# A change to a kernel

A Trainium2 kernel in raw Bass. Each change is traced through the code before it is run; then its result is given, and at the end why.

## The inputs

From the reference program:

~~~python
kernel_name = 'mk_vit_tower_d1_tok_img1024_r4_432049'
~~~

The reference program's inputs, by name, type and shape:

~~~text
x: float32 [4, 512, 256, 4]
L0_tok_weight: float32 [256, 4]
L0_tok_weighted_sum: float32 [256, 256]
L0_attn_scale1: float32 [256]
L0_attn_scale2: float32 [256]
L0_attn_gamma: float32 [256]
L0_attn_qkv_w: float32 [768, 256]
L0_attn_proj_w: float32 [256, 256]
L0_attn_proj_b: float32 [256]
L0_attn_conv1_w: float32 [512, 256]
L0_attn_conv1_b: float32 [512]
L0_attn_conv2_w: float32 [256, 512]
L0_attn_conv2_b: float32 [256]
L0_ffn_w_freq_real: float32 [256, 256]
L0_ffn_w_freq_imag: float32 [256, 256]
L0_ffn_bias: float32 [256]
~~~

## The kernel

This version passes the check below. Parts that the changes do not touch are left out, as marked.

~~~python
from contextlib import ExitStack
import concourse.bass as bass
from concourse import mybir
F32 = mybir.dt.float32
F32R = mybir.dt.float32r
ALU = mybir.AluOpType
ACT = mybir.ActivationFunctionType
P = 128
B = 4
T = 512
TT = T // P
C = 256
CH = C // P
D = 4
HID = 512
HT = HID // P
# ... lines 17 to 21 left out
V_SCALE1, V_SCALE2, V_GAMMA, V_PROJB, V_CONV2B, V_FFNB, V_CONV1B, V_END = 0, 2, 4, 6, 8, 10, 12, 16
TOK_BANK = 0
MEAN1_BANK, STAT_BANK, RNORM_BANK, RSTD_BANK = 2, 3, 4, 5
DFT_U_BANK, DFT_V_BANK = 6, 7
# ... lines 26 to 36 stand in the diff
    with ExitStack() as ctx:
        def sb(name, shape, dt=F32):
            return ctx.enter_context(nc.sbuf_tensor(name, shape, dt))
        def sem(name):
            return ctx.enter_context(nc.semaphore(name))
        x_ring = sb("x_ring", [P, D, CH * T])
        xhi_ring = sb("xhi_ring", [P, D, CH * T], F32R)
        xlo_ring = sb("xlo_ring", [P, D, CH * T], F32R)
        late = x_ring[:, :, :].rearrange("p a n -> p (a n)")
        g = late[:, 0:HT * T].rearrange("p (j n) -> p j n", j=HT)
        sq2 = late[:, HT * T:(HT + CH) * T].rearrange("p (c n) -> p c n", c=CH)
        xn2 = late[:, (HT + CH) * T:(HT + 2 * CH) * T].rearrange("p (c n) -> p c n", c=CH)
        ghi = xhi_ring[:, :, :].rearrange("p a n -> p (a n)").rearrange("p (r j n) -> p r j n", r=2, j=HT)
        glo = xlo_ring[:, :, :].rearrange("p a n -> p (a n)").rearrange("p (r j n) -> p r j n", r=2, j=HT)
        wtok = sb("wtok", [P, D, CH * C])
        wtok_hi = sb("wtok_hi", [P, D, CH * C], F32R)
        wtok_lo = sb("wtok_lo", [P, D, CH * C], F32R)
        stage = wtok[:, :, :].rearrange("p a n -> p (a n)")
        q = wtok[:, :, :].rearrange("p a n -> p (a n)").rearrange("p (r c n) -> p r c n", r=2, c=CH)
        qz_hi = wtok_hi[:, :, :].rearrange("p a n -> p (a n)").rearrange("p (r c n) -> p r c n", r=2, c=CH)
        qz_lo = wtok_lo[:, :, :].rearrange("p a n -> p (a n)").rearrange("p (r c n) -> p r c n", r=2, c=CH)
# ... lines 58 to 65 left out
        xn_hi = sb("xn_hi", [P, B, CH, T], F32R)
        xn_lo = sb("xn_lo", [P, B, CH, T], F32R)
        hsum = sb("hsum", [P, T])
        ws_sb = hsum
        hc = sb("hc", [P, CH, T])
# ... lines 71 to 77 left out
        c2_hi = sb("c2_hi", [P, HT, C], F32R)
# ... lines 79 to 81 left out
        vecs = sb("vecs", [P, V_END])
# ... lines 83 to 85 left out
        mean_w = sb("mean_w", [P, P])
        ones = sb("ones", [P, 1])
        headmask = sb("headmask", [P, P])
        kv_masked = sb("kv_masked", [P, CH, P])
        kvt = sb("kvt", [P, CH, P])
        rstd = sb("rstd", [P, T])
        neg_b_sb = rstd[:].rearrange("p (c n) -> p c n", c=CH)
        row_sum = sb("row_sum", [P, 2, CH])
        row_mean = sb("row_mean", [P, 2, CH])
        ksum_masked = sb("ksum_masked", [P, CH, HPH])
        g_hi = sb("g_hi", [P, CH, C], F32R)
        g_lo = sb("g_lo", [P, CH, C], F32R)
# ... lines 98 to 106 left out
        ps = ctx.enter_context(nc.psum_tensor("ps", [P, 8, T], F32))
        def tok(t, b):
            return t[:, :, b * T:(b + 1) * T]
        x_in = [sem(f"x_in{s}") for s in range(D)]
        w_rest_in = sem("w_rest_in")
        ws_in, w_in, vec_in, qkv_in, proj_in, c1_in, c2_in, dft_in = (
            sem(n) for n in ("ws_in", "w_in", "vec_in", "qkv_in", "proj_in", "c1_in", "c2_in", "dft_in"))
        out_sent = sem("out_sent")
        v_ones, kvt_done, kvt_ready, sqsum1_ready, sqsum2_ready, sqsum3_ready, rstd_ready, scaled = (
            sem(n) for n in ("v_ones", "kvt_done", "kvt_ready", "sqsum1_ready", "sqsum2_ready", "sqsum3_ready",
                             "rstd_ready", "scaled"))
        consts_ready, id_zeroed, mask_step, gains_ready = (
            sem(n) for n in ("consts_ready", "id_zeroed", "mask_step", "gains_ready"))
        wtok_ready, wtok_hi_ready, wtok_lo_ready = sem("wtok_ready"), sem("wtok_hi_ready"), sem("wtok_lo_ready")
        xhi_ready, xlo_ready, tok_half0, tok_chunk, h_ready = (
            sem(n) for n in ("xhi_ready", "xlo_ready", "tok_half0", "tok_chunk", "h_ready"))
# ... lines 123 to 125 left out
        hsum1_ready, mean1_done, hc1_ready, sq1_ready, ss1_done, st1_ready, rn1_ready, bc1_done = (
            sem(n) for n in ("hsum1_ready", "mean1_done", "hc1_ready", "sq1_ready", "ss1_done", "st1_ready",
                             "rn1_ready", "bc1_done"))
        u_ready, xn_ready, ub_ready, xnhi_ready, xnlo_ready = (
            sem(n) for n in ("u_ready", "xn_ready", "ub_ready", "xnhi_ready", "xnlo_ready"))
        qkv_done, ksq_ready, qsq_ready, k_ready, q_ready, v_ready = (
            sem(n) for n in ("qkv_done", "ksq_ready", "qsq_ready", "k_ready", "q_ready", "v_ready"))
        kv_done, kvm_ready, den_done, den_ready, z_ready, zx_ready, zt_done = (
            sem(n) for n in ("kv_done", "kvm_ready", "den_done", "den_ready", "z_ready", "zx_ready", "zt_done"))
# ... lines 135 to 137 left out
        sq2_ready, ss2_done, st2_ready, rn2_ready, bc2_done, xn2_ready, xn2hi_ready, xn2lo_ready, hx_ready = (
            sem(n) for n in ("sq2_ready", "ss2_done", "st2_ready", "rn2_ready", "bc2_done", "xn2_ready",
                             "xn2hi_ready", "xn2lo_ready", "hx_ready"))
        c1_done, gelu_ready, gehi_ready, gelo_ready, c2_done, h1_ready = (
            sem(n) for n in ("c1_done", "gelu_ready", "gehi_ready", "gelo_ready", "c2_done", "h1_ready"))
        hsum3_ready, mean3_done, hc3_ready, sq3_ready, ss3_done, st3_ready, rn3_ready, bc3_done = (
            sem(n) for n in ("hsum3_ready", "mean3_done", "hc3_ready", "sq3_ready", "ss3_done", "st3_ready",
                             "rn3_ready", "bc3_done"))
        n_ready, nhi_ready, nlo_ready, ffn_done, out_ready = (
            sem(n) for n in ("n_ready", "nhi_ready", "nlo_ready", "ffn_done", "out_ready"))
        QKV, CONV1, CONV2 = range(3)
        block = ctx.enter_context(nc.Block())
        @block.sync
        def _(sp):
# ... lines 152 to 177 left out
            for b in range(B):
                for o in range(CH):
                    sp.wait_ge(out_ready, CH * b + o + 1)
                    sp.dma_start(out[o, :, b * T:(b + 1) * T], h[:, o, b * T:(b + 1) * T]).then_inc(out_sent, 16)
            sp.wait_ge(out_sent, 16 * CH * B)
        @block.tensor
        def _(pe):
# ... lines 185 to 188 left out
            def tok_mix(b, d):
                if b == 0:
                    pe.wait_ge(wtok_lo_ready, d + 1)
                pe.wait_ge(xlo_ready, D * b + d + 1)
                for o in range(CH):
                    if b >= 1 and d == 0:
                        pe.wait_ge(h_ready, CH * (b - 1) + o + 1)
                    for i in range(CH):
                        wc = slice(i * C + o * P, i * C + o * P + P)
                        mm = split_mm(ps[:, TOK_BANK + o, :], wtok_hi[:, d, wc], wtok_lo[:, d, wc],
                                      xhi_ring[:, d, i * T:(i + 1) * T], xlo_ring[:, d, i * T:(i + 1) * T],
                                      d == 0 and i == 0, d == D - 1 and i == CH - 1)
                    if d == D - 1 and o == 0:
                        mm.then_inc(tok_half0, 1)
                mm.then_inc(tok_chunk, 1)
            def mean(b, bank, ready, prev_used, done):
                pe.wait_ge(ready, b + 1)
                if b >= 1:
                    pe.wait_ge(prev_used, b)
                nc.tensor.matmul(ps[:, bank, :], mean_w[:], hsum[:], start=True, stop=True).then_inc(done, 1)
            def square_sums(b, squares, ready, col, done):
                pe.wait_ge(ready, b + 1)
                for t in range(TT):
                    mm = nc.tensor.matmul(ps[:, STAT_BANK, col + t:col + t + 1], squares[:, 0, t * P:(t + 1) * P],
                                          ones[:, 0:1], start=True, stop=True)
                mm.then_inc(done, 1)
            def broadcast(bank, per_token):
                for t in range(TT):
                    mm = nc.tensor.transpose(ps[:, bank, t * P:(t + 1) * P],
# ... lines 218 to 228 left out
            def bc2(b):
                pe.wait_ge(rn2_ready, b + 1)
# ... lines 231 to 237 stand in the diff
                broadcast(RSTD2_BANK, rn3[:]).then_inc(bc3_done, 1)
            def dft_uv(n):
                pe.wait_ge(negb_ready, 1)
                for m in range(CH):
                    for s, (a, f) in enumerate((((0, 0), (1, 1)), ((0, 1), (2, 0)))[n]):
                        src = freq_sb[:, a] if a < 2 else neg_b_sb
# ... lines 244 to 248 left out
            def dft_m():
                pe.wait_ge(uv_ready, 2)
                pe.wait_ge(hc1_ready, B)
# ... lines 252 to 258 left out
            def qkv(b, j):
                n = (TT + CH) * b + j
                bank = QKV_BANKS[n % 4]
# ... lines 262 to 289 left out
            def kv(b):
                pe.wait_ge(k_ready, b + 1)
                pe.wait_ge(v_ready, TT * (b + 1))
                if b == 0:
                    pe.wait_ge(mlo_ready, 1)
                    pe.wait_ge(v_ones, 2)
                else:
                    pe.wait_ge(glo_ready, b)
                r = b % 2
                for c in range(CH):
                    for t in range(TT):
                        mm = nc.tensor.matmul(ps[:, KV_BANK, c * (P + 1):(c + 1) * (P + 1)],
                                              k[:, r, t, c * P:(c + 1) * P], v[:, r, t, c, :],
                                              start=(t == 0), stop=(t == TT - 1))
                mm.then_inc(kv_done, 1)
            def kv_turn(b):
# ... lines 306 to 308 left out
                mm.then_inc(kvt_done, 1)
            def denominators(b):
                pe.wait_ge(kvm_ready, b + 1)
# ... lines 312 to 321 stand in the diff
                        mm = nc.tensor.matmul(ps[:, STAT_BANK, col:col + HPH], q[:, b % 2, c, t * P:(t + 1) * P],
                                              ksum_masked[:, c, :], start=True, stop=True)
                mm.then_inc(den_done, 1)
            def z_channels(b):
                pe.wait_ge(zx_ready, b + 1)
                if b == 0:
                    pe.wait_ge(xn_ready, B)
                    pe.wait_ge(u_ready, B)
# ... lines 330 to 336 left out
            def kv_proj(b):
                pe.wait_ge(kvt_ready, b + 1)
# ... lines 339 to 369 left out
            def conv2(b):
                if b == 0:
                    pe.wait_ge(wlo_ready, CONV2 + 1)
                for o in range(CH):
                    if b == 0:
                        pe.wait_ge(x1_ready, CH * (B - 1) + o + 1)
                    else:
                        pe.wait_ge(h1_ready, CH * (b - 1) + o + 1)
                    for j in range(HT):
                        if o == 0:
                            pe.wait_ge(gelo_ready, HT * b + j + 1)
                        cols = slice(o * P, (o + 1) * P)
                        mm = split_mm(ps[:, CONV2_BANK + o, :], c2_hi[:, j, cols], c2_lo[:, j, cols],
                                      ghi[:, b % 2, j, :], glo[:, b % 2, j, :], j == 0, j == HT - 1)
                    mm.then_inc(c2_done, 1)
            def ffn(b):
                pe.wait_ge(nlo_ready, b + 1)
                if b == 0:
                    pe.wait_ge(mlo_ready, 1)
                for o in range(CH):
                    if b == 0 and o == 0:
                        pe.wait_ge(xn2_ready, B)
                    elif b == 0:
                        pe.wait_ge(glo_ready, B)
                    else:
                        pe.wait_ge(scaled, CH * (b - 1) + o + 1)
                    for c in range(CH):
                        cols = slice(o * P, (o + 1) * P)
                        mm = split_mm(ps[:, FFN_BANKS[o], :], m_hi[:, c, cols], m_lo[:, c, cols],
                                      xn_hi[:, b, c, :], xn_lo[:, b, c, :], c == 0, c == CH - 1)
                    mm.then_inc(ffn_done, 1)
            def mean1(b):
                mean(b, MEAN1_BANK, hsum1_ready, hc1_ready, mean1_done)
            def ss1(b):
                if b >= 1:
# ... lines 405 to 415 stand in the diff
                if b == 0:
                    pe.wait_ge(v_ready, TT * B)
                mean(b, MEAN2_BANK, hsum3_ready, rstd_ready, mean3_done)
            def ss3(b):
                if b == 0:
                    pe.wait_ge(st2_ready, B)
                else:
                    pe.wait_ge(st3_ready, b)
                square_sums(b, sq, sqsum3_ready, SS3_COL, ss3_done)
            pe.wait_ge(consts_ready, 5)
            for b in range(B):
# ... lines 427 to 434 left out
                if b >= 1:
                    bc1(b - 1)
# ... lines 437 to 444 stand in the diff
            for j in range(2, TT + CH):
                qkv(0, j)
            for b in range(1, B):
# ... lines 448 to 453 stand in the diff
                if b >= 2:
                    attention(b - 2)
# ... lines 456 to 483 stand in the diff
            ss2(3)
            for j in range(HT):
                conv1(2, j)
            bc2(3)
            mean3(0)
            conv2(1)
# ... lines 490 to 492 left out
            ffn(0)
# ... lines 494 to 496 left out
            mean3(1)
            conv2(2)
# ... lines 499 to 510 stand in the diff
        @block.scalar
        def _(act):
            def copy(dst, src, done):
                nc.scalar.activation(dst, src, ACT.Copy).then_inc(done, 1)
# ... lines 515 to 517 left out
            def x_split(b, d):
                act.wait_ge(x_in[d], 16 * (b + 1))
                if b >= 1:
                    act.wait_ge(tok_chunk, D * (b - 1) + d + 1)
                copy(xhi_ring[:, d, :], x_ring[:, d, :], xhi_ready)
            def h_out(b):
                for o in range(CH):
                    if o == 0:
                        act.wait_ge(tok_half0, b + 1)
                    else:
                        act.wait_ge(tok_chunk, D * (b + 1))
                    copy(h[:, o, b * T:(b + 1) * T], ps[:, TOK_BANK + o, :], h_ready)
            def square1(b):
                act.wait_ge(hc1_ready, b + 1)
                if b >= 1:
                    act.wait_ge(ss1_done, b)
                nc.scalar.activation(sq[:], hc[:], ACT.Square).then_inc(sq1_ready, 1)
            def xn_split(b):
                act.wait_ge(xn_ready, b + 1)
                copy(xn_hi[:, b], hc[:], xnhi_ready)
            def weight_split(n, dst, src):
                act.wait_ge(wscaled, n + 1)
                copy(dst, src, whi_ready)
# ... lines 541 to 578 left out
            def square2(b):
                act.wait_ge(x1_ready, CH * (b + 1))
                if b >= 1:
                    act.wait_ge(ss2_done, b)
                nc.scalar.activation(sq2, tok(u, b), ACT.Square).then_inc(sq2_ready, 1)
            def xn2_split(b):
                act.wait_ge(xn2_ready, b + 1)
                copy(xn_hi[:, b], xn2, xn2hi_ready)
            def gelu(b, j):
                act.wait_ge(c1_done, HT * b + j + 1)
                if b >= 1:
                    act.wait_ge(gelo_ready, HT * (b - 1) + j + 1)
                nc.scalar.activation(g[:, j, :], ps[:, CONV1_BANK + (HT * b + j) % 2, :], ACT.Gelu,
                                     bias=vecs[:, V_CONV1B + j:V_CONV1B + j + 1]).then_inc(gelu_ready, 1)
            def gelu_hi(b, j):
                act.wait_ge(gelu_ready, HT * b + j + 1)
                if b >= 2:
                    act.wait_ge(c2_done, CH * (b - 1))
                copy(ghi[:, b % 2, j, :], g[:, j, :], gehi_ready)
            def square3(b):
                act.wait_ge(hc3_ready, b + 1)
                if b >= 1:
                    act.wait_ge(ss3_done, b)
                nc.scalar.activation(sq[:], hc[:], ACT.Square).then_inc(sq3_ready, 1)
            def h1_split(b):
                act.wait_ge(h1_ready, CH * (b + 1))
                copy(xn_hi[:, b], tok(h, b), nhi_ready)
            def rstd_out(b):
                act.wait_ge(bc3_done, b + 1)
                if b >= 1:
                    act.wait_ge(scaled, CH * b)
                copy(rstd[:], ps[:, RSTD2_BANK, :], rstd_ready)
            def m_split():
                act.wait_ge(m_done, 1)
                nc.scalar.activation(m_hi[:].rearrange("p c n -> p (c n)"), ps[:, DFT_M_BANK, :], ACT.Copy,
                                     scale=1.0 / C).then_inc(mhi_ready, 1)
            for d in range(D):
# ... lines 616 to 619 left out
            for b in range(B):
                h_out(b)
                if b + 1 < B:
# ... lines 623 to 633 stand in the diff
                    weight_split(QKV, qkv_hi[:].rearrange("p c n -> p (c n)"), stage[:, 0:CH * 3 * C])
                if b == 1:
                    weight_split(CONV1, c1_hi[:].rearrange("p c n -> p (c n)"), stage[:, 0:CH * HID])
                if b + 2 < B:
                    x_split(b + 2, 2)
# ... lines 639 to 685 stand in the diff
            xn2_split(3)
            square3(0)
            gelus(3, 0)
            h1_split(1)
            gelus(3, 1)
            rstd_out(0)
            gelus(3, 2, 3)
# ... lines 693 to 700 stand in the diff
        @block.gpsimd
        def _(pool):
            def constants():
                nc.gpsimd.memset(ones[:], 1.0).then_inc(consts_ready, 1)
                nc.gpsimd.memset(mean_w[:], 1.0 / C).then_inc(consts_ready, 1)
# ... lines 706 to 714 left out
                                        pattern=[[-DH, HPH], [0, DH]], channel_multiplier=1).then_inc(mask_step, 1)
# ... lines 716 to 721 stand in the diff
                                        ALU.mult).then_inc(gains_ready, 1)
                for n, col in enumerate((V_PROJB, V_CONV2B)):
                    nc.gpsimd.tensor_tensor(gbias[:, 2 * n:2 * n + 2], vecs[:, col:col + 2],
                                            vecs[:, V_GAMMA:V_GAMMA + 2], ALU.mult).then_inc(gains_ready, 1)
# ... lines 726 to 734 left out
            def weight_lo(n, dst, hi, src):
                pool.wait_ge(whi_ready, n + 1)
                nc.gpsimd.tensor_tensor(dst, src, hi.bitcast(F32), ALU.subtract).then_inc(wlo_ready, 1)
# ... lines 738 to 745 left out
            def u_bias(b):
                pool.wait_ge(u_ready, b + 1)
                for c in range(CH):
                    a = u[:, c, b * T:(b + 1) * T]
                    nc.gpsimd.tensor_scalar(a, a, gbias[:, c:c + 1], 1.0, ALU.add, ALU.mult).then_inc(ub_ready, 1)
            def xn_lo_split(b):
                pool.wait_ge(xnhi_ready, b + 1)
                nc.gpsimd.tensor_tensor(xn_lo[:, b], hc[:], xn_hi[:, b].bitcast(F32),
                                        ALU.subtract).then_inc(xnlo_ready, 1)
            def rn_pow(b, st, ready, rn, used, done):
                pool.wait_ge(ready, b + 1)
                if b >= 1:
                    pool.wait_ge(used, b)
                nc.gpsimd.tensor_tensor(rn[:], st[:], minus_half[:, 0:TT], ALU.pow).then_inc(done, 1)
            def hsum3(b):
                pool.wait_ge(h1_ready, CH * (b + 1))
                if b >= 1:
                    pool.wait_ge(mean3_done, b)
                nc.gpsimd.tensor_tensor(hsum[:], h[:, 0, b * T:(b + 1) * T], h[:, 1, b * T:(b + 1) * T],
                                        ALU.add).then_inc(hsum3_ready, 1)
            def square_sum(b, squares, ready, done):
                pool.wait_ge(ready, b + 1)
                nc.gpsimd.tensor_tensor(squares[:, 0, :], squares[:, 0, :], squares[:, 1, :], ALU.add).then_inc(done, 1)
            def rn2_pow(b):
                rn_pow(b, st2, st2_ready, rn2, bc2_done, rn2_ready)
# ... lines 771 to 782 stand in the diff
                    weight_lo(QKV, qkv_lo[:].rearrange("p c n -> p (c n)"), qkv_hi[:].rearrange("p c n -> p (c n)"),
                              stage[:, 0:CH * 3 * C])
# ... lines 785 to 796 left out
            for r in range(2):
                nc.gpsimd.memset(v[:, r, :, :, P:P + 1], 1.0).then_inc(v_ones, 1)
# ... lines 799 to 808 left out
        def _(dve):
            def wtok_build(d):
                if d == 1:
                    dve.wait_ge(w_rest_in, 16)
                for c in range(CH):
# ... lines 814 to 823 stand in the diff
                                        ALU.subtract).then_inc(xlo_ready, 1)
            def hsum1(b):
                dve.wait_ge(h_ready, CH * (b + 1))
                if b >= 1:
                    dve.wait_ge(mean1_done, b)
                nc.vector.tensor_tensor(hsum[:], h[:, 0, b * T:(b + 1) * T], h[:, 1, b * T:(b + 1) * T],
                                        ALU.add).then_inc(hsum1_ready, 1)
            def mean_bank(bank):
                return ps[:, bank:bank + 1, :].to_broadcast([P, CH, T])
            def center1(b):
                dve.wait_ge(mean1_done, b + 1)
                if b >= 1:
                    dve.wait_ge(xnlo_ready, b)
                nc.vector.tensor_tensor(hc[:], tok(h, b), mean_bank(MEAN1_BANK), ALU.subtract).then_inc(hc1_ready, 1)
            def stats1(b):
# ... lines 839 to 842 left out
                nc.vector.tensor_scalar(st1[:, TT:2 * TT], ps[:, STAT_BANK, SS1_COL:SS1_COL + TT], 1.0 / C, LN_EPS,
                                        ALU.mult, ALU.add).then_inc(st1_ready, 1)
            def normalize1(b):
                dve.wait_ge(sq1_ready, b + 1)
                dve.wait_ge(bc1_done, 2 * b + 2)
# ... lines 848 to 853 stand in the diff
            def uv_center(n):
# ... lines 855 to 860 left out
                nc.vector.tensor_scalar(row_mean[:, n], row_sum[:, n], 1.0 / C, None, ALU.mult).then_inc(uv_mean, 1)
                dve.wait_ge(uv_mean, n + 1)
                nc.vector.tensor_tensor(a, a, row_mean[:, n].unsqueeze(2).to_broadcast([P, CH, C]),
                                        ALU.subtract).then_inc(uv_ready, 1)
            def m_lo_split():
                dve.wait_ge(mhi_ready, 1)
                nc.vector.scalar_tensor_tensor(out=m_lo[:].rearrange("p c n -> p (c n)"), in0=ps[:, DFT_M_BANK, :],
                                               scalar=1.0 / C, in1=m_hi[:].rearrange("p c n -> p (c n)").bitcast(F32),
                                               op0=ALU.mult, op1=ALU.subtract).then_inc(mlo_ready, 1)
            def v_copy(b, t):
                dve.wait_ge(ksq_ready, TT * b + t + 1)
                if b >= 2:
                    dve.wait_ge(kv_done, b - 1)
                bank = QKV_BANKS[((TT + CH) * b + t) % 4]
                nc.vector.tensor_copy(v[:, b % 2, t, :, 0:P],
                                      ps[:, bank, C:2 * C].rearrange("p (c n) -> p c n", c=CH)).then_inc(v_ready, 1)
# ... lines 877 to 895 left out
            def reciprocals(b):
                dve.wait_ge(den_done, b + 1)
                nc.vector.tensor_scalar(den[:], ps[:, STAT_BANK, DEN_COL:DEN_COL + TT * CH * HPH], DEN_EPS, None,
                                        ALU.add).then_inc(den_ready, 1)
                dve.wait_ge(den_ready, b + 1)
                if b >= 1:
                    dve.wait_ge(zx_ready, b)
                nc.vector.reciprocal(z[:], den[:]).then_inc(z_ready, 1)
            def scale_q(b):
                dve.wait_ge(zt_done, b + 1)
                nc.vector.tensor_tensor(q[:, b % 2], q[:, b % 2], ps[:, Z_BANK:Z_BANK + CH, :],
                                        ALU.mult).then_inc(qz_ready, 1)
# ... lines 908 to 911 left out
            def g_lo_split(b):
                dve.wait_ge(ghi_ready, b + 1)
                nc.vector.tensor_tensor(g_lo[:].rearrange("p c n -> p (c n)"), ps[:, KV_BANK, :],
                                        g_hi[:].rearrange("p c n -> p (c n)").bitcast(F32),
                                        ALU.subtract).then_inc(glo_ready, 1)
            def x1(b):
                for o in range(CH):
                    dve.wait_ge(attn_done, CH * b + o + 1)
                    dve.wait_ge(ub_ready, CH * b + o + 1)
                    a = u[:, o, b * T:(b + 1) * T]
                    nc.vector.scalar_tensor_tensor(out=a, in0=ps[:, Z_BANK + o, :],
                                                   scalar=vecs[:, V_GAMMA + o:V_GAMMA + o + 1], in1=a,
                                                   op0=ALU.mult, op1=ALU.add).then_inc(x1_ready, 1)
            def stats2(b):
                dve.wait_ge(ss2_done, b + 1)
                if b >= 1:
                    dve.wait_ge(rn2_ready, b)
                nc.vector.tensor_copy(st2[:], ps[:, STAT_BANK, SS2_COL:SS2_COL + TT]).then_inc(st2_ready, 1)
            def normalize2(b):
                dve.wait_ge(bc2_done, b + 1)
                if b >= 1:
                    dve.wait_ge(xn2lo_ready, b)
                nc.vector.tensor_tensor(xn2, tok(u, b), mean_bank(RMS_BANK), ALU.mult).then_inc(xn2_ready, 1)
            def xn2_lo_split(b):
                dve.wait_ge(xn2hi_ready, b + 1)
                nc.vector.tensor_tensor(xn_lo[:, b], xn2, xn_hi[:, b].bitcast(F32), ALU.subtract).then_inc(xn2lo_ready, 1)
            def h_plus_x1(b):
                dve.wait_ge(x1_ready, CH * (b + 1))
                for o in range(CH):
                    cols = slice(b * T, (b + 1) * T)
                    nc.vector.scalar_tensor_tensor(out=h[:, o, cols], in0=u[:, o, cols], scalar=gbias[:, 2 + o:3 + o],
                                                   in1=h[:, o, cols], op0=ALU.add, op1=ALU.add).then_inc(hx_ready, 1)
            def gelu_split(b, j):
                dve.wait_ge(gehi_ready, HT * b + j + 1)
                nc.vector.tensor_tensor(glo[:, b % 2, j, :], g[:, j, :], ghi[:, b % 2, j, :].bitcast(F32),
                                        ALU.subtract).then_inc(gelo_ready, 1)
            def h1(b):
                for o in range(CH):
                    dve.wait_ge(c2_done, CH * b + o + 1)
                    dve.wait_ge(hx_ready, CH * b + o + 1)
                    a = h[:, o, b * T:(b + 1) * T]
                    nc.vector.scalar_tensor_tensor(out=a, in0=ps[:, CONV2_BANK + o, :],
                                                   scalar=vecs[:, V_GAMMA + o:V_GAMMA + o + 1], in1=a,
                                                   op0=ALU.mult, op1=ALU.add).then_inc(h1_ready, 1)
            def center3(b):
                dve.wait_ge(mean3_done, b + 1)
                if b >= 1:
                    dve.wait_ge(sq3_ready, b)
                nc.vector.tensor_tensor(hc[:], tok(h, b), mean_bank(MEAN2_BANK), ALU.subtract).then_inc(hc3_ready, 1)
            def stats3(b):
                dve.wait_ge(ss3_done, b + 1)
                if b >= 1:
                    dve.wait_ge(rn3_ready, b)
                nc.vector.tensor_scalar(st3[:], ps[:, STAT_BANK, SS3_COL:SS3_COL + TT], 1.0 / C, LN_EPS,
                                        ALU.mult, ALU.add).then_inc(st3_ready, 1)
            def h1_lo_split(b):
                dve.wait_ge(nhi_ready, b + 1)
                nc.vector.tensor_tensor(xn_lo[:, b], tok(h, b), xn_hi[:, b].bitcast(F32),
                                        ALU.subtract).then_inc(nlo_ready, 1)
            def result(b):
                for o in range(CH):
                    dve.wait_ge(ffn_done, CH * b + o + 1)
                    dve.wait_ge(rstd_ready, b + 1)
                    if o == 0:
                        dve.wait_ge(nlo_ready, b + 1)
                    nc.vector.tensor_tensor(xn2[:, o, :], ps[:, FFN_BANKS[o], :], rstd[:], ALU.mult).then_inc(scaled, 1)
                for o in range(CH):
                    dve.wait_ge(scaled, CH * b + o + 1)
                    a = h[:, o, b * T:(b + 1) * T]
                    nc.vector.scalar_tensor_tensor(out=a, in0=xn2[:, o, :], scalar=vecs[:, V_FFNB + o:V_FFNB + o + 1],
                                                   in1=a, op0=ALU.add, op1=ALU.add).then_inc(out_ready, 1)
# ... lines 983 to 1005 stand in the diff
                if b == 3:
                    uv_center(0)
                    uv_center(1)
                stats1(b)
# ... lines 1010 to 1024 stand in the diff
                if b >= 2:
                    x1(b - 2)
# ... lines 1027 to 1057 stand in the diff
            stats2(3)
            gelu_split(2, 0)
# ... lines 1060 to 1076 left out
            center3(1)
            h_plus_x1(3)
            h1(2)
# ... lines 1080 to 1091 stand in the diff
    import numpy as np
    import concourse.bacc as bacc
# ... lines 1094 to 1121 left out
~~~

## The check

Each version is built for the chip and then run in the instruction-level simulator with its race detector on. The run must end, and the outputs must be finite and agree with the reference within bounds. A version can fail by a data race, a semaphore race, a deadlock, NaN or inf, wrong values, a read of memory that it has not written, or a refusal by the build. The simulator fills memory that was never written with NaN and refuses most reads of bytes that still belong to an earlier tile. The race detector takes semaphore waits and drains, with what follows from them, as order. Queue order serves between TensorE's matmuls and transposes, except in the row-tile case below; on another engine it does not order a compute instruction's write after an earlier compute instruction's read, whatever the distance. It also counts as data races, when nothing orders them, two engines on one PSUM bank and 32-partition quadrant, reads included; two matmuls from different row tiles of one tiling mode into one bank and quadrant; and two Pool instructions in which different Q7 cores both read or both write the same 16 partitions, the cores being counted from each operand's start partition. A wait on an engine's compute instruction covers its earlier compute instructions. Most reads of SBUF or PSUM bytes last written under another tensor's name are refused, padding included.

## Change 1, to the kernel above

~~~diff
--- before.py
+++ after.py
@@ -26,11 +26,11 @@
 QKV_BANKS = (0, 1, 6, 7)
 KV_BANK = 2
 Z_BANK = 4
-RMS_BANK = 1
+RMS_BANK = 0
 CONV1_BANK = 6
-FFN_BANKS = (1, 2)
+FFN_BANKS = (0, 2)
 CONV2_BANK = 4
-MEAN2_BANK, RSTD2_BANK = 0, 0
+MEAN2_BANK, RSTD2_BANK = 1, 1
 DFT_M_BANK = 2
 DEN_COL, SS1_COL, SS2_COL, SS3_COL = 0, 64, 72, 80
 def build(nc, x, ws, w, vec, qkv_w, proj_w, conv1_w, conv2_w, dft, freq, out):
@@ -231,7 +231,7 @@
                 if b >= 1:
                     pe.wait_ge(xn2_ready, b)
                 else:
-                    pe.wait_ge(v_ready, TT * B)
+                    pe.wait_ge(v_ready, TT * (B - 1) + 3)
                 broadcast(RMS_BANK, rn2[:]).then_inc(bc2_done, 1)
             def bc3(b):
                 pe.wait_ge(rn3_ready, b + 1)
@@ -312,10 +312,10 @@
                 pe.wait_ge(q_ready, b + 1)
                 if b == 0:
                     pe.wait_ge(st1_ready, B)
-                elif b == 3:
-                    pe.wait_ge(st2_ready, 2)
+                elif b == 1:
+                    pe.wait_ge(den_ready, 1)
                 else:
-                    pe.wait_ge(den_ready, b)
+                    pe.wait_ge(st2_ready, b - 1)
                 for t in range(TT):
                     for c in range(CH):
                         col = DEN_COL + (t * CH + c) * HPH
@@ -405,11 +405,9 @@
                     pe.wait_ge(st1_ready, b)
                 square_sums(b, sq, sqsum1_ready, SS1_COL, ss1_done)
             def ss2(b):
-                if b == 0:
-                    pe.wait_ge(den_ready, 3)
-                elif b == 2:
-                    pe.wait_ge(den_ready, 4)
-                else:
+                if b + 2 <= B:
+                    pe.wait_ge(den_ready, b + 2)
+                if b == B - 1:
                     pe.wait_ge(st2_ready, b)
                 square_sums(b, sq2, sqsum2_ready, SS2_COL, ss2_done)
             def mean3(b):
@@ -437,8 +435,8 @@
             dft_uv(0)
             mean1(3)
             dft_uv(1)
+            qkv(0, 0)
             ss1(3)
-            qkv(0, 0)
             qkv(0, 1)
             dft_m()
             bc1(3)
@@ -448,6 +446,8 @@
                 qkv(b, 0)
                 qkv(b, 1)
                 kv(b - 1)
+                if b == 3:
+                    ss2(0)
                 qkv(b, 2)
                 kv_turn(b - 1)
                 denominators(b - 1)
@@ -456,28 +456,28 @@
                 qkv(b, 3)
                 kv_proj(b - 1)
                 z_channels(b - 1)
+                if b == 3:
+                    bc2(0)
                 qkv(b, 4)
                 if b == 3:
-                    ss2(0)
+                    ss2(1)
                 qkv(b, 5)
+            kv(3)
             attention(2)
-            bc2(0)
-            kv(3)
-            ss2(1)
             kv_turn(3)
+            bc2(1)
             conv1(0, 0)
             denominators(3)
             conv1(0, 1)
             kv_proj(3)
-            bc2(1)
+            ss2(2)
             conv1(0, 2)
             z_channels(3)
             conv1(0, 3)
-            ss2(2)
             conv1(1, 0)
+            bc2(2)
             conv1(1, 1)
             attention(3)
-            bc2(2)
             conv1(1, 2)
             conv1(1, 3)
             conv2(0)
@@ -499,12 +499,12 @@
             ss3(1)
             ffn(1)
             bc3(1)
+            conv2(3)
             mean3(2)
-            conv2(3)
+            ffn(2)
             ss3(2)
-            ffn(2)
+            mean3(3)
             bc3(2)
-            mean3(3)
             ffn(3)
             ss3(3)
             bc3(3)
@@ -623,11 +623,11 @@
                     x_split(b + 1, 3)
                 if b >= 1:
                     xn_split(b - 1)
+                square1(b)
+                if b == 3:
+                    weight_split(CONV2, c2_hi[:].rearrange("p c n -> p (c n)"), stage[:, 0:HT * C])
                 if b + 2 < B:
                     x_split(b + 2, 0)
-                if b == 3:
-                    weight_split(CONV2, c2_hi[:].rearrange("p c n -> p (c n)"), stage[:, 0:HT * C])
-                square1(b)
                 if b + 2 < B:
                     x_split(b + 2, 1)
                 if b == 0:
@@ -639,47 +639,48 @@
             m_split()
             k_square(0, 0)
             k_square(0, 1)
-            xn_split(3)
             k_square(0, 2)
             k_square(0, 3)
             k_exp(0)
+            xn_split(3)
             q_square(0, 0)
             q_square(0, 1)
             q_exp(0)
             for b in range(1, B):
                 k_square(b, 0)
                 k_square(b, 1)
+                if b == 3:
+                    square2(0)
                 k_square(b, 2)
                 z_expand(b - 1)
                 k_square(b, 3)
+                if b == 3:
+                    square2(1)
                 g_split(b - 1)
                 k_exp(b)
                 qz_split(b - 1)
                 q_square(b, 0)
                 q_square(b, 1)
                 q_exp(b)
-                if b >= 2:
-                    square2(b - 2)
             def gelus(b, *tiles):
                 for j in tiles:
                     gelu(b, j)
                     gelu_hi(b, j)
             xn2_split(0)
+            square2(2)
             gelus(0, 0)
             z_expand(3)
             gelus(0, 1)
+            xn2_split(1)
             g_split(3)
-            square2(2)
             gelus(0, 2)
-            xn2_split(1)
             qz_split(3)
             gelus(0, 3)
-            gelus(1, 0, 1)
-            gelu(1, 2)
+            gelus(1, 0)
             xn2_split(2)
-            gelu_hi(1, 2)
-            gelus(1, 3)
+            gelus(1, 1)
             square2(3)
+            gelus(1, 2, 3)
             gelus(2, 0)
             h1_split(0)
             gelus(2, 1, 2, 3)
@@ -693,8 +694,8 @@
             square3(1)
             h1_split(2)
             rstd_out(1)
+            h1_split(3)
             square3(2)
-            h1_split(3)
             rstd_out(2)
             square3(3)
             rstd_out(3)
@@ -716,6 +717,10 @@
                 pool.wait_ge(mask_step, 2)
                 nc.gpsimd.affine_select(out=m3, in_=m3, compare_op=ALU.is_ge, fill=0.0, base=DH - 1,
                                         pattern=[[DH, HPH], [0, DH]], channel_multiplier=-1).then_inc(consts_ready, 1)
+            def wtok_lo_split(d):
+                pool.wait_ge(wtok_hi_ready, d + 1)
+                nc.gpsimd.tensor_tensor(wtok_lo[:, d, :], wtok[:, d, :], wtok_hi[:, d, :].bitcast(F32),
+                                        ALU.subtract).then_inc(wtok_lo_ready, 1)
             def gains():
                 pool.wait_ge(vec_in, 16)
                 nc.gpsimd.tensor_scalar(gain[:], vecs[:, V_SCALE1:V_SCALE1 + 4], RMS_GAIN, 1.0, ALU.mult,
@@ -771,12 +776,12 @@
             def rn3_pow(b):
                 rn_pow(b, st3, st3_ready, rn3, bc3_done, rn3_ready)
             constants()
+            for d in range(D):
+                wtok_lo_split(d)
             gains()
             pool.wait_ge(gains_ready, 3)
             scale_weights(0, 3 * C, qkv_in)
             for b in range(B):
-                if b >= 1:
-                    xn_lo_split(b - 1)
                 square_sum(b, sq, sq1_ready, sqsum1_ready)
                 rn1_pow(b)
                 if b == 0:
@@ -814,10 +819,6 @@
                     last = nc.vector.tensor_tensor(wtok[:, d, c * C:(c + 1) * C], ws_sb[:, c * C:(c + 1) * C],
                                                    w_bc[:, d, :], ALU.mult)
                 last.then_inc(wtok_ready, 1)
-            def wtok_lo_split(d):
-                dve.wait_ge(wtok_hi_ready, d + 1)
-                nc.vector.tensor_tensor(wtok_lo[:, d, :], wtok[:, d, :], wtok_hi[:, d, :].bitcast(F32),
-                                        ALU.subtract).then_inc(wtok_lo_ready, 1)
             def x_lo_split(b, d):
                 dve.wait_ge(xhi_ready, D * b + d + 1)
                 nc.vector.tensor_tensor(xlo_ring[:, d, :], x_ring[:, d, :], xhi_ring[:, d, :].bitcast(F32),
@@ -848,6 +849,10 @@
                 nc.vector.tensor_tensor(tok(u, b), hc[:], mean_bank(RSTD_BANK), ALU.mult).then_inc(u_ready, 1)
                 dve.wait_ge(u_ready, b + 1)
                 nc.vector.tensor_tensor(hc[:], hc[:], mean_bank(RNORM_BANK), ALU.mult).then_inc(xn_ready, 1)
+            def xn_lo_split(b):
+                dve.wait_ge(xnhi_ready, b + 1)
+                nc.vector.tensor_tensor(xn_lo[:, b], hc[:], xn_hi[:, b].bitcast(F32),
+                                        ALU.subtract).then_inc(xnlo_ready, 1)
             def neg_b():
                 dve.wait_ge(dft_in, 32)
                 nc.vector.tensor_scalar(neg_b_sb, freq_sb[:, 1], -1.0, None, ALU.mult).then_inc(negb_ready, 1)
@@ -983,23 +988,24 @@
             dve.wait_ge(ws_in, 16)
             dve.wait_ge(w_in, 16)
             wtok_build(0)
+            wtok_build(1)
             for d in range(D):
-                wtok_lo_split(d)
                 x_lo_split(0, d)
-                if d + 1 < D:
-                    wtok_build(d + 1)
+                if d + 2 < D:
+                    wtok_build(d + 2)
             for d in range(3):
                 x_lo_split(1, d)
             for b in range(B):
+                hsum1(b)
                 if b >= 1:
                     normalize1(b - 1)
-                hsum1(b)
                 if b + 1 < B:
                     x_lo_split(b + 1, 3)
+                if b >= 1:
+                    xn_lo_split(b - 1)
+                center1(b)
                 if b + 2 < B:
                     x_lo_split(b + 2, 0)
-                center1(b)
-                if b + 2 < B:
                     x_lo_split(b + 2, 1)
                 if b == 1:
                     neg_b()
@@ -1010,15 +1016,17 @@
                 if b + 2 < B:
                     x_lo_split(b + 2, 2)
             v_copy(0, 0)
+            v_copy(0, 1)
             m_lo_split()
-            v_copy(0, 1)
-            normalize1(3)
             v_copy(0, 2)
             v_copy(0, 3)
+            normalize1(3)
             for b in range(1, B):
                 v_copy(b, 0)
                 v_copy(b, 1)
                 kv_mask(b - 1)
+                if b == 3:
+                    stats2(0)
                 v_copy(b, 2)
                 kvt_out(b - 1)
                 reciprocals(b - 1)
@@ -1027,31 +1035,31 @@
                 v_copy(b, 3)
                 g_lo_split(b - 1)
                 scale_q(b - 1)
+                if b == 3:
+                    normalize2(0)
                 qz_lo_split(b - 1)
-            stats2(0)
-            x1(2)
-            normalize2(0)
+            stats2(1)
             kv_mask(3)
             xn2_lo_split(0)
+            x1(2)
             kvt_out(3)
-            stats2(1)
+            normalize2(1)
+            reciprocals(3)
             gelu_split(0, 0)
-            reciprocals(3)
+            xn2_lo_split(1)
+            g_lo_split(3)
             gelu_split(0, 1)
-            g_lo_split(3)
-            normalize2(1)
-            xn2_lo_split(1)
+            stats2(2)
+            scale_q(3)
             gelu_split(0, 2)
-            scale_q(3)
             qz_lo_split(3)
             gelu_split(0, 3)
-            stats2(2)
+            normalize2(2)
+            xn2_lo_split(2)
             gelu_split(1, 0)
             gelu_split(1, 1)
             x1(3)
-            normalize2(2)
             gelu_split(1, 2)
-            xn2_lo_split(2)
             gelu_split(1, 3)
             h_plus_x1(0)
             h1(0)
@@ -1080,12 +1088,12 @@
             h1_lo_split(2)
             stats3(1)
             result(1)
-            center3(2)
             h1(3)
             h1_lo_split(3)
+            center3(2)
             stats3(2)
+            center3(3)
             result(2)
-            center3(3)
             stats3(3)
             result(3)
 def kernel(**inputs):
~~~

### Trace

1. The diff, in its order:
- Constants: RMS_BANK 1→0, FFN_BANKS (1,2)→(0,2), MEAN2/RSTD2 bank 0→1.
- bc2: the b=0 wait on `v_ready` drops from 16 to 15.
- denominators and ss2: new waits on `den_ready`/`st2_ready` guarding STAT_BANK 3.
- TensorE order: qkv(0,0) before ss1(3); ss2(0) moved earlier within trip b=3, bc2(0), ss2(1) pulled into it; kv(3), bc2(1), ss2(2), bc2(2) moved; in the tail conv2(3), ffn(2), mean3(3) moved.
- ScalarE order: square1, CONV2 split, xn_split(3), square2, xn2_split, gelus, h1_split(3).
- wtok_lo_split moves from VectorE to Pool (`wtok_lo`, `wtok_lo_ready`).
- Pool loop loses xn_lo_split(b-1); VectorE gains it (`xn_lo`, `xnlo_ready`).
- VectorE order: wtok_build, hsum1, center1, x_lo_split, normalize1(3), stats2, normalize2, center3.

2. Banks 0 and 1. QKV uses n = 6b+j over (0,1,6,7). In b=3, n=18..23 gives banks 6,7,0,1,6,7. Bank 0's last tile is j=2, drained by v_copy(3,2), the 15th v increment; `TT * (B - 1) + 3` is 15. v_copy itself waits `ksq_ready`. Bank 1's last tile is j=3, and mean3(0) waits `v_ready` 16. ffn(0), o=0 takes bank 0 after `xn2_ready` 4, which is normalize2(3), the last reader of RMS. o=1 takes bank 2 after `glo_ready` 4. The swap closes.

3. STAT_BANK sequence. denominators(1) waits `den_ready` 1. ss2(0) waits `den_ready` 2, from reciprocals(1). denominators(2) waits `st2_ready` 1, from stats2(0). ss2(1) waits `den_ready` 3. denominators(3) waits `st2_ready` 2. ss2(2) waits `den_ready` 4. ss2(3) skips the first branch (5 <= 4 is false) and waits `st2_ready` 3. ss3(0) waits `st2_ready` 4. Each TensorE write thus follows VectorE's preceding read of the bank.

4. Does ss2(0) in trip b=3 stall that trip? It needs `sqsum2_ready` 1, from Pool after square2(0), which ScalarE issues after k_square(3,1); x1(0) was done in trip 2. qkv(3,1) precedes ss2(0) on TensorE. ss2(1) needs square2(1), after k_square(3,3) and x1(1); attention(1) and qkv(3,3) come before it. bc2(0) needs stats2(0), already issued after kv_mask(2), and v_copy(3,2). No cycle on the printed lines; Pool's order here is left out.

5. wtok_lo on Pool. Operands are SBUF, which the Trainium skill's GPSIMD reference allows, PSUM being what it forbids. Pool waits `wtok_hi_ready` d+1; the ScalarE copy behind it is left out. TensorE still waits `wtok_lo_ready` d+1, whose printed increments now all come from Pool. VectorE builds 0 and 1, then x_lo_split(0,0), then build 2; nothing printed in VectorE's loop waits on Pool. `ws_sb` is `hsum`: hsum1(0) waits `h_ready` 2, which follows tok_mix and so every build. This closes.

6. xn_lo on VectorE. In trip b: hsum1(b), normalize1(b-1), xn_lo_split(b-1) waiting `xnhi_ready` b, then center1(b) waiting `xnlo_ready` b before it overwrites `hc`. ScalarE issues xn_split(b-1) before square1(b), so no loop forms. The call for b=3 is not printed in VectorE's hunks, and the Pool definition stays, so its call would lie in left-out Pool lines. If Pool issues it, its increment comes after `xnhi_ready` 4, hence after normalize1(3), later than every center1 wait. No two increments compete for a printed wait.

7. x_split(b+2,0) and its low half now follow square1 and center1. center1(0) needs mean1(0), which needs hsum1(0) only; tok_mix(1,*) uses chunks split before the loop, plus (1,3), split before center1(0). The exact interleave in TensorE's loop is left out; the printed part shows no demand for chunk (2,0) ahead of mean1(0).

8. The tail on TensorE now reads: bc3(1), conv2(3), mean3(2), ffn(2), ss3(2), mean3(3), bc3(2), ffn(3), ss3(3), bc3(3). Can mean3 run ahead of the previous bc3? The helper says `if b >= 1: pe.wait_ge(prev_used, b)`, and mean3 calls `mean(b, MEAN2_BANK, hsum3_ready, rstd_ready, mean3_done)`. The waits are:
- mean3(1): `rstd_ready` 1, from rstd_out(0). That needs bc3(0), which lies in left-out lines.
- mean3(2): `rstd_ready` 2, from rstd_out(1), which needs `bc3_done` 2. bc3(1) is printed before it, so it can be met.
- mean3(3): `rstd_ready` 3.

9. Who gives the third `rstd_ready`? The printed source is `copy(rstd[:], ps[:, RSTD2_BANK, :], rstd_ready)` in rstd_out, one increment per call. ScalarE's tail is rstd_out(1), h1_split(3), square3(2), rstd_out(2), square3(3), rstd_out(3), so the third is rstd_out(2). It begins `act.wait_ge(bc3_done, b + 1)`, that is 3. `bc3_done` rises by one at the end of each bc3, on the last transpose, so 3 needs bc3(2). bc3(2) stands directly behind mean3(3) in TensorE's stream. mean3(3) waits for rstd_out(2), which waits for bc3(2), which waits in the queue behind mean3(3).

10. Could reordering in hardware let bc3(2) pass? The Trainium skill's TensorE page says MATMULs keep program order and only LDWEIGHTS is pulled ahead; a semaphore wait in TensorE's stream stands before bc3(2) anyway. Could an extra `rstd_ready` arrive? The printed ScalarE stream calls rstd_out once per b, and bc3(0) to bc3(2) are the only sources of the first three `bc3_done`. The old order had bc3(2) before mean3(3), so its wait could be met. VectorE makes matters no better: center3(3) now precedes result(2) and waits `mean3_done` 4, so it stops as well.

11. Remaining places. `hc`: center3(3) waits `sq3_ready` 3, and square3(2) precedes rstd_out(2), so that is consistent. h1_split(3) needs h1(3), from conv2(3), which TensorE issues before mean3(2). hsum3(3) waits `mean3_done` 3 and is reachable. These add no fault ahead of step 9.

12. Weighed up: the bank swap, STAT_BANK waits and engine moves close on the printed lines, apart from the left-out pieces named. The tail has a three-link cycle that holds on every schedule: mean3(3) on `rstd_ready` 3, rstd_out(2) on `bc3_done` 3, bc3(2) behind mean3(3). The forecast is that the run stops near its end with TensorE, ScalarE and VectorE waiting for ever.

Verdict before the run: it deadlocks (chance of passing: 3 in 100).

### Result

The version deadlocked.

~~~text
DeadlockException: Deadlock detected!
simulate(): machine quiescent with 18 timeline(s) still parked — deadlock:
  Core 0: PE waits for ACT, ACT waits for PE.
  Core 0: PE is stuck at I-1198 (Matmult, kernel.py:208): rstd_ready (Sem120) is 2 and must be >= 3. ACT I-1563 (Activation, kernel.py:514) would add 1, but comes 1 instruction after I-1562, where ACT is stuck; 1 more instruction would add to it.
  Core 0: ACT is stuck at I-1562 (EventSemaphore, just before kernel.py:514): bc3_done (Sem202) is 2 and must be >= 3. PE I-1203 (Matmult, kernel.py:217) would add 1, but comes 4 instructions after I-1198, where PE is stuck; 1 more instruction would add to it.
  Core 0: SP is stuck at I-102 (DMACopy, kernel.py:181): out_ready (Sem207) is 4 and must be >= 5. DVE I-2132 (TensorScalarPtr, kernel.py:986) would add 1, but comes 6 instructions after I-2122, where DVE is stuck; 3 more instructi
~~~

## Trying a fix

Steps 8 and 9 found it: PE's I-1198 is mean3(3), with `rstd_ready` at 2 of 3; ACT's I-1562 is the wait of rstd_out(2), with `bc3_done` at 2 of 3. The repair puts bc3(2) back before mean3(3). The message's end is cut.

~~~diff
--- before.py
+++ after.py
@@ -504,6 +504,6 @@
             ffn(2)
             ss3(2)
+            bc3(2)
             mean3(3)
-            bc3(2)
             ffn(3)
             ss3(3)
~~~

bc3(2) needs `rn3_ready` 3, from Pool's rn3_pow(2) after stats3(2), which precedes center3(3) on VectorE. Its transposes thus follow center3(2)'s read of bank 1, and rstd_out(2) then supplies `rstd_ready` 3 for mean3(3). center3(3) and result(2) follow without a loop. The new order of center3(3) before result(2) holds, since rstd_out(2) asks only for `scaled` 4, from result(1). The remaining risk is a race or wrong value in moved work that the stop hid. Chance of passing: 88 in 100.

The patched version passed the check.

The run ends within the checks, so no second fault that the check finds lay behind the stop in the parts that the patch leaves unchanged; the patched version was not run on a chip. The patch cures the fault and gives up one part of the change, `mean3(3)` ahead of `bc3(2)`; `center3(3)` before `result(2)` stays. The forecast's "asks only for `scaled` 4" is false: `rstd_out(2)` also waits `act.wait_ge(bc3_done, b + 1)`. That count comes from `bc3(2)`, which needs Pool's `rn3_pow(2)` after `stats3(2)` and not `result(2)`, so the order still holds. The change's other hunks were not tested alone.

## Why change 1 failed

The deciding rule rests on the code and the message: an engine's queue holds at an unmet wait, so a call cannot wait for what a later call on its own queue sets off.

The wait in `mean` is needed, since it keeps the mean in bank 1 off the row that `rstd_out` has yet to read.

The Trainium skill's page on debugging hangs lists unsatisfiable semaphore waits as a cause of hangs, so a chip would hang too (not run).

The trace in hindsight. Step 9 decided it, after step 8 had listed the tail in order and given the wait of `mean3(3)`. The message bears out both, and step 10's statement that VectorE stops as well; steps 8 to 10 hold.

Steps 4, 5, 6 and 7 rested partly on left-out lines: Pool's order, the ScalarE copy behind `wtok_hi_ready`, the call `xn_lo_split(3)`, and TensorE's loop interleave. The patched version passed with these parts unchanged, so none of them hid a fault that the check finds.

To carry over. When a change reorders calls on one engine's queue, check for each call that changed places with another, moved itself or not, that no wait in it depends, directly or through other engines, on an increment made by a call now queued behind it.
